# A change to a kernel

A Trainium2 kernel in raw Bass. Each change is traced through the code before it is run; then its result is given, and at the end why.

## The inputs

From the reference program:

~~~python
kernel_name = 'mk_audio_tower_d1_tok_aud1d768_r4_e2d1c7'
~~~

The reference program's inputs, by name, type and shape:

~~~text
x: float32 [64, 20000]
L0_tok_mel_filters: float32 [40, 51]
L0_tok_dct: float32 [13, 40]
L0_tok_w_proj: float32 [13, 192]
L0_tok_b_proj: float32 [192]
L0_attn_Wq: float32 [192, 192]
L0_attn_Wk: float32 [192, 192]
L0_attn_Wv: float32 [192, 192]
L0_attn_Wo: float32 [192, 192]
L0_attn_proj: float32 [64, 16]
L0_ffn_Wqk: float32 [192, 384]
L0_ffn_bqk: float32 [384]
L0_ffn_Wv: float32 [3, 192, 64]
L0_ffn_bv: float32 [3, 64]
L0_ffn_conv_w: float32 [64, 1, 3]
L0_ffn_conv_b: float32 [64]
L0_ffn_glob: float32 [4, 64]
L0_ffn_pos_bias: float32 [64, 64]
L0_ffn_Wg1: float32 [192, 32]
L0_ffn_bg1: float32 [32]
L0_ffn_Wg2: float32 [32, 3]
L0_ffn_bg2: float32 [3]
L0_ffn_Wp: float32 [192, 192]
L0_ffn_bp: float32 [192]
~~~

## The kernel

This version passes the check below. Parts that the changes do not touch are left out, as marked.

~~~python
import itertools
import concourse.bass as bass
from concourse import mybir
from contextlib import ExitStack
BATCH, AUDIO = 64, 20000
FRAME, STEP = 100, 160
S = 1 + (AUDIO - FRAME) // STEP
NFFT = FRAME // 2 + 1
NPOW = FRAME
NMEL, NMFCC, DIM = 40, 13, 192
NY = NMFCC + 1
NL = 3 * NMEL
KP = NL + 2
HW = DIM + NY
HEADS, DH, M = 12, 16, 64
HH = HEADS // 2
# ... lines 17 to 19 left out
SP = S + 1
KT = DIM // 2
G = 4
NG = BATCH // G
LN_EPS = 1e-5
LOG_EPS = 1e-6
LN_1E4 = 9.210340371976184
NEG = -1e30
PAIRS = [(0, 0), (0, 1), (0, 2), (1, 0), (1, 1), (2, 0)]
KY = len(PAIRS) * NY
KB = 3 * HEADS
KZ = KY + KB
ZW = 2 * KZ
def audio_tower(nc, ins, out):
    fp32, bf16, f32r = mybir.dt.float32, mybir.dt.bfloat16, mybir.dt.float32r
    ALU, ACT, AX = mybir.AluOpType, mybir.ActivationFunctionType, mybir.AxisListType.X
    ctx = ExitStack()
    def sb(name, shape, dt=fp32):
        return ctx.enter_context(nc.sbuf_tensor(name, shape, dt))
    def sem(name):
        return ctx.enter_context(nc.semaphore(name))
    with ctx:
        dft = sb("dft", [FRAME, NPOW])
        ident = sb("ident", [128, 128])
        identb = sb("identb", [128, 128], bf16)
        causalb = sb("causalb", [S, NE, S], bf16)
        ones = sb("ones", [128, 128])
        onesb = sb("onesb", [128, 128], bf16)
        bd = sb("bd", [128, 2])
        log_eps = sb("log_eps", [128, 1])
        neg_half = sb("neg_half", [128, G])
        mel2 = sb("mel2", [NPOW, NL])
        pd = sb("pd", [KP, HW])
        pdh = sb("pdh", [KP, HW], f32r)
        pdr = sb("pdr", [KP, HW], f32r)
        less_e = sb("less_e", [KP, 2])
        w_raw = sb("w_raw", [KY, 2 * DIM], bf16)
        w_q0 = sb("w_q0", [KY, HEADS * M], bf16)
        w_qe = sb("w_qe", [KZ, HEADS * M], bf16)
        w_ke = sb("w_ke", [KZ, HEADS * M], bf16)
        w_vo = sb("w_vo", [HH * NY, 2, DIM])
        f_w = sb("f_w", [128, 2, FW])
        f_bvg = sb("f_bvg", [3, DIM + NH])
        f_wh = sb("f_wh", [128, 2, FW], f32r)
        f_wl = sb("f_wl", [128, 2, FW], f32r)
        f_bqk = sb("f_bqk", [128, 3])
        f_bparts = sb("f_bparts", [3, DIM + NH], bf16)
        f_wp = sb("f_wp", [KT + 1, 2, DIM])
        f_wg2 = sb("f_wg2", [S, NE, NH + 1])
        less_b = sb("less_b", [3, 2])
        f_cw = sb("f_cw", [HD, 3])
        f_cb = sb("f_cb", [HD, 1])
        h_all = sb("h_all", [S, BATCH, HW])
        zt_all = sb("zt_all", [S, BATCH, ZW], bf16)
        ysT_all = sb("ysT_all", [KY, BATCH, S], bf16)
        y_all = sb("y_all", [S, BATCH, NY])
        yk_all = sb("yk_all", [S, BATCH, 3, NY + 1], bf16)
        own = ExitStack()
        def tmp(name, shape, dt=fp32):
            return own.enter_context(nc.sbuf_tensor(name, shape, dt))
        heads = tmp("heads", [KB, HEADS * M])
        headsb = tmp("headsb", [KB, HEADS * M], bf16)
        less_q = tmp("less_q", [KZ, 2])
        less_k = tmp("less_k", [KZ, 2])
        blk = tmp("blk", [KT, HH * NY])
        causal = tmp("causal", [S, S])
        dctx = tmp("dctx", [NY, KP])
        wpb = tmp("wpb", [NY, DIM])
        wpc = tmp("wpc", [NY, DIM])
        wrow = tmp("wrow", [NY, 2])
        wpcT = tmp("wpcT", [KT, 2, NY])
        wpcT6 = tmp("wpcT6", [KT, 2, KY])
        wqk_a = tmp("wqk_a", [KT, 2, 2 * DIM])
        wv_a = tmp("wv_a", [KT, 2, DIM])
        wo_a = tmp("wo_a", [KT, 2, DIM])
        projb = tmp("projb", [KT, HH * M])
        a6 = tmp("a6", [KT, 4, KB + KY + KB])
        avT = tmp("avT", [KT, 2, HH * NY])
        part = [[tmp(f"part{p}{i}", [KZ, HH * M], bf16) for i in range(2)] for p in range(2)]
        rest = [tmp(f"rest{i}", [KZ, HH * M]) for i in range(2)]
        bank = [ctx.enter_context(nc.psum_tensor(f"bank{i}", [128, 512], fp32)) for i in range(8)]
        w_in = sem("w_in")
        s_pe, s_act, s_dve, s_pool = sem("s_pe"), sem("s_act"), sem("s_dve"), sem("s_pool")
        first = [
            (wpb[:, :], ins["wpb"]), (dctx[:, :], ins["dctx"]), (ident[:, :], ins["ident"]),
            (wqk_a[:, :, 0:DIM], ins["wq"].rearrange("(t p) n -> p t n", t=2)),
            (wqk_a[:, :, DIM:2 * DIM], ins["wk"].rearrange("(t p) n -> p t n", t=2)),
            (wv_a[:, :, :], ins["wv"].rearrange("(t p) n -> p t n", t=2)),
            (blk[:, :], ins["blk"]), (projb[:, :], ins["projb"]),
            (wo_a[:, :, :], ins["wo"].rearrange("(t p) n -> p t n", t=2)),
            (less_q[:, :], ins["less_q"]), (less_k[:, :], ins["less_k"]), (heads[:, :], ins["heads"]),
        ]
        later = [
            (dft[:, :], ins["dft"]), (mel2[:, :], ins["mel2"]), (pd[:, DIM:HW], ins["dctxT"]), (less_e[:, :], ins["less_e"]),
            (bd[:, :], ins["bd"]), (causal[:, :], ins["causal"]),
            (f_w[:, 0, :], ins["f_w"][0:128, :]), (f_w[0:64, 1, :], ins["f_w"][128:DIM, :]),
            (f_w[64:128, 1, :], ins["f_w"][128:DIM, :]), (f_bqk[:, :], ins["f_bqk"]),
            (f_bvg[:, :], ins["f_bvg"].broadcast_to([3, DIM + NH])),
            (f_wp[0:KT, :, :], ins["f_wp"].rearrange("(t p) n -> p t n", t=2)),
            (f_wp[KT:KT + 1, 1, :], ins["f_bp"]),
            (f_wg2[:, :, :].rearrange("p e n -> p (e n)"), ins["f_wg2"].broadcast_to([S, NE * (NH + 1)])),
            (less_b[:, :], ins["less_b"]), (f_cw[:, :], ins["f_cw"]), (f_cb[:, :], ins["f_cb"]),
        ]
        loads = first + later
        def rep(x, lo, n):
            return a6[:, x, lo:lo + n]
        chunks = [(w_raw, slice(0, 2 * DIM), KY, less_k, [(wpcT6[:, t, :], wqk_a[:, t, :]) for t in range(2)])]
        for half in range(2):
            cols = slice(half * HH * M, (half + 1) * HH * M)
            chunks.append((w_q0, cols, KY, less_k, [(rep(half, KB, KY), projb[:, :])]))
            chunks.append((w_ke, cols, KY, less_k, [(rep(2 + half, KB, KY), projb[:, :])]))
            chunks.append((w_qe, cols, KZ, less_q, [(rep(half, 0, KZ), projb[:, :])]))
        NC = len(chunks)
        c_pe, c_p0, c_x1, c_p1, c_x2 = sem("c_pe"), sem("c_p0"), sem("c_x1"), sem("c_p1"), sem("c_x2")
        heads_b, heads_in = sem("heads_b"), sem("heads_in")
        w_later = sem("w_later")
        def issue(eng, half):
            for n, (dst, src) in enumerate(loads):
                if n % 2 == half:
                    eng.dma_start(dst, src).then_inc(w_in if n < len(first) else w_later, 16)
        with nc.Block() as block:
            @block.sync
            def _(sp):
                issue(sp, 0)
                sp.wait_ge(heads_b, 1)
# ... lines 145 to 151 stand in the diff
                for n in range(NC + 1):
                    if n < NC:
                        rows = chunks[n][2]
                        act.wait_ge(c_pe, n + 1)
                        if n >= 2:
                            act.wait_ge(c_x1, n - 1)
                        nc.scalar.activation(part[0][n % 2][0:rows, :], bank[4 + n % 4][0:rows, 0:HH * M], ACT.Copy)\
                            .then_inc(c_p0, 1)
                    if n > 0:
                        c = n - 1
                        rows = chunks[c][2]
                        act.wait_ge(c_x1, c + 1)
                        if c >= 2:
                            act.wait_ge(c_x2, c - 1)
                        nc.scalar.activation(part[1][c % 2][0:rows, :], rest[c % 2][0:rows, :], ACT.Copy).then_inc(c_p1, 1)
            @block.gpsimd
            def _(pool):
                nc.gpsimd.memset(a6[:, :, :], 0.0).then_inc(s_pool, 1)
                nc.gpsimd.memset(yk_all[:, :, :, :], 0.0).then_inc(s_pool, 1)
                pool.wait_ge(s_pool, 2)
                nc.gpsimd.memset(yk_all[:, :, 0, NY:NY + 1], 1.0)
                nc.gpsimd.memset(onesb[:, :], 1.0)
                nc.gpsimd.memset(ones[:, :], 1.0)
                nc.gpsimd.memset(log_eps[:, :], LOG_EPS)
                nc.gpsimd.memset(neg_half[:, :], -0.5)
                pool.wait_ge(w_in, 16 * len(first))
                nc.gpsimd.tensor_copy(headsb[:, :], heads[:, :]).then_inc(heads_b, 1)
            @block.tensor
            def _(pe):
                pe.wait_ge(w_in, 16 * len(first))
                nc.tensor.matmul(bank[0][0:KP, 0:DIM], dctx[:, :], wpb[:, :], start=True, stop=True)\
                    .then_inc(s_pe, 1)
                pe.wait_ge(s_dve, 1)
                for t in range(2):
# ... lines 186 to 201 left out
                for n, (dst, cols, rows, later_rows, terms) in enumerate(chunks):
                    if n >= 4:
                        pe.wait_ge(c_x1, n - 3)
                    for t, (l, r) in enumerate(terms):
                        last = nc.tensor.matmul(bank[4 + n % 4][0:rows, 0:HH * M], l, r, start=(t == 0),
# ... lines 207 to 209 left out
            def _(dve):
# ... lines 211 to 213 left out
                link(nc.vector.tensor_scalar(wrow[:, 1:2], wrow[:, 0:1], 1.0 / DIM, None, ALU.mult))
                link(nc.vector.tensor_scalar(wpc[:, :], wpb[:, :], wrow[:, 1:2], None, ALU.subtract))
# ... lines 216 to 220 left out
                for t in range(2):
                    link(nc.vector.tensor_copy(
                        wpcT6[:, t, :].rearrange("p (r n) -> p r n", n=NY),
                        wpcT[:, t:t + 1, :].broadcast_to([KT, len(PAIRS), NY])))
# ... lines 225 to 227 left out
                for n in range(4):
                    src = bank[2][0:KT, n * NY:(n + 1) * NY].rearrange("p (r n) -> p r n", r=1)
                    link(nc.vector.tensor_scalar(
                        a6[:, n, KB:KB + KY].rearrange("p (r n) -> p r n", n=NY),
                        src.broadcast_to([KT, len(PAIRS), NY]), 0.5, None, ALU.mult))
                for n in range(2):
                    src = bank[2][0:KT, (4 + n) * NY:(5 + n) * NY].rearrange("p (r n) -> p r n", r=1)
                    link(nc.vector.tensor_tensor(
                        avT[:, n, :].rearrange("p (r n) -> p r n", n=NY),
                        src.broadcast_to([KT, HH, NY]), blk[:, :].rearrange("p (r n) -> p r n", n=NY), ALU.mult))
# ... lines 238 to 241 left out
                for n in range(NC + 1):
                    if n < NC:
# ... lines 244 to 247 left out
                        nc.vector.scalar_tensor_tensor(rest[n % 2][0:rows, :], part[0][n % 2][0:rows, :], later_rows[0:rows, 0:1],
                                                       bank[4 + n % 4][0:rows, 0:HH * M], ALU.mult, ALU.add).then_inc(c_x1, 1)
                    if n > 0:
                        dst, cols, rows, later_rows, _ = chunks[n - 1]
                        dve.wait_ge(c_p1, n)
                        nc.vector.scalar_tensor_tensor(dst[0:rows, cols], part[1][(n - 1) % 2][0:rows, :], later_rows[0:rows, 1:2],
                                                       rest[(n - 1) % 2][0:rows, :], ALU.mult, ALU.add).then_inc(c_x2, 1)
                dve.wait_ge(w_later, 16 * len(later))
                link(nc.vector.tensor_copy(pdh[:, :], pd[:, :]))
                nc.vector.scalar_tensor_tensor(pdr[:, :], pdh[:, :], less_e[:, 1:2], pd[:, :], ALU.mult, ALU.add)
                nc.vector.tensor_copy(identb[:, :], ident[:, :])
                nc.vector.tensor_copy(causalb[:, :, :],
                                      causal[:, :].rearrange("p (e s) -> p e s", e=1).broadcast_to([S, NE, S]))
# ... lines 261 to 273 left out
    for t in range(first * unroll):
        step(t, t % unroll, t // unroll)
    with eng.Fori(first, items // unroll) as i:
        for j in range(unroll):
            step(i * unroll + j, j, i)
    for t in range(items, items + skew):
        step(t, t % unroll, t // unroll)
def there(t, items):
    return not isinstance(t, int) or 0 <= t < items
def wait(eng, s, n):
    if not isinstance(n, int) or n > 0:
        eng.wait_ge(s, n)
COUNTS = itertools.count()
def wait_apart(eng, s, n, *others):
    if isinstance(n, int):
        for x in (*others, (s, n)):
            wait(eng, *x)
        return
    with eng.register(f"count{next(COUNTS)}") as r:
        eng.reg_add(r, n, 0)
        for x in others:
            wait(eng, *x)
        eng.wait_ge(s, 1)
        eng.wait_ge(s, r)
def with_exitstack_sb(phase):
    def run(nc, sem, *rest):
        with ExitStack() as own:
            phase(nc, lambda name, shape, dt=mybir.dt.float32: own.enter_context(nc.sbuf_tensor(name, shape, dt)),
                  sem, *rest)
    return run
@with_exitstack_sb
def tokens(nc, sb, sem, bank, ins, out, v):
    fp32, bf16, f32r = mybir.dt.float32, mybir.dt.bfloat16, mybir.dt.float32r
    ALU, ACT = mybir.AluOpType, mybir.ActivationFunctionType
    ident, identb, dft, mel2, pdr, less_e, ones = (
# ... lines 309 to 314 stand in the diff
    xT = [sb(f"xT{i}", [FRAME, T]) for i in range(2)]
    power = [sb(f"power{i}", [NPOW, T]) for i in range(2)]
    logE = [sb(f"logE{i}", [NL, G, S]) for i in range(2)]
    logEh = [sb(f"logEh{i}", [NL, G, S], f32r) for i in range(2)]
    logEp = [sb(f"logEp{i}", [KP, G, SP], f32r) for i in range(2)]
    stats = [sb(f"stats{i}", [S, G, 6]) for i in range(2)]
    mv = [sb(f"mv{i}", [S, G, 2]) for i in range(2)]
    vare = [sb(f"vare{i}", [S, G]) for i in range(2)]
    rstd = [sb(f"rstd{i}", [S, G]) for i in range(2)]
    yrest = sb("yrest", [S, G, NY])
    bp0, bp1 = sb("bp0", [3, DIM + NH], bf16), sb("bp1", [3, DIM + NH], bf16)
    brest = sb("brest", [3, DIM + NH])
    x_in = [sem(f"x_in{i}") for i in range(2)]
    p_xT, p_dft, p_mel, p_hy, p_ysT = (sem(n) for n in ("p_xT", "p_dft", "p_mel", "p_hy", "p_ysT"))
    a_xT, a_pow, a_log, a_h = (sem(n) for n in ("a_xT", "a_pow", "a_log", "a_h"))
    d_stat, d_y, d_ysT, d_var, d_aggr, d_log = (sem(n) for n in ("d_stat", "d_y", "d_ysT", "d_var", "d_aggr", "d_log"))
    g_rstd, g_yk = sem("g_rstd"), sem("g_yk")
    B_XT, B_DFT, B_MEL, B_HY, B_YST = bank[0], bank[1], bank[2], bank[3:5], bank[5]
    SKEW = 7
    frames = ins["x"].rearrange("b (f s) -> f b s", s=STEP)
    def gsl(t):
        return bass.ds(t * G, G)
    with nc.Block() as block:
        @block.sync
        def _(sp):
            def step(t, j, i):
                if there(t, NG):
# ... lines 342 to 347 stand in the diff
                if there(t, NG):
                    wait(pe, x_in[j], (t - j) * 8 + 16)
                    wait(pe, a_xT, t)
                    for b in range(G):
                        last = nc.tensor.transpose(B_XT[0:FRAME, b * S:(b + 1) * S], xg[j][:, b, :], ident[0:S, 0:S])
                    last.then_inc(p_xT, 1)
                if there(t - 1, NG):
                    wait(pe, a_xT, t)
                    wait(pe, a_pow, t - 1)
                    nc.tensor.matmul(B_DFT[0:NPOW, 0:T], dft[:, :], xT[1 - j][:, :], start=True, stop=True)\
                        .then_inc(p_dft, 1)
                if there(t - 2, NG):
                    wait(pe, a_pow, t - 1)
                    wait(pe, a_log, t - 2)
                    nc.tensor.matmul(B_MEL[0:NL, 0:T], mel2[:, :], power[j][:, :], start=True, stop=True)\
                        .then_inc(p_mel, 1)
                if there(t - 3, NG):
                    wait(pe, d_log, t - 2)
                    wait(pe, a_h, t - 3)
                    for b in range(G):
                        last = nc.tensor.matmul(B_HY[b // 2][0:S, (b % 2) * HW:(b % 2 + 1) * HW],
                                                logEp[1 - j][:, b, 0:S], pdr[:, :], start=True, stop=True)
                    last.then_inc(p_hy, 1)
                if there(t - 6, NG):
                    wait(pe, d_y, 5 * (t - 5))
                    wait(pe, d_ysT, t - 6)
                    for b in range(G):
                        last = nc.tensor.matmul(B_YST[0:KY, b * S:(b + 1) * S], zt_all[:, (t - 6) * G + b, KB:KB + KY],
                                                identb[0:S, 0:S], start=True, stop=True)
                    last.then_inc(p_ysT, 1)
            pipeline(pe, step, NG, 2, SKEW)
        @block.scalar
        def _(act):
            def step(t, j, i):
                if there(t, NG):
# ... lines 383 to 385 left out
                if there(t - 1, NG):
                    wait(act, p_dft, t)
                    wait(act, p_mel, t - 2)
                    nc.scalar.activation(power[1 - j][:, :], B_DFT[0:NPOW, 0:T], ACT.Square).then_inc(a_pow, 1)
                if there(t - 2, NG):
                    wait(act, p_mel, t - 1)
                    wait(act, d_log, t - 3)
                    for x in (logE, logEh):
                        last = nc.scalar.activation(x[j][:, :, :], B_MEL[0:NL, 0:T].rearrange("p (b s) -> p b s", b=G), ACT.Ln,
                                                    bias=log_eps[0:NL, :])
                    last.then_inc(a_log, 1)
                if there(t - 3, NG):
                    wait(act, p_hy, t - 2)
                    for half in range(2):
                        last = nc.scalar.activation(
                            h_all[:, bass.ds((t - 3) * G + 2 * half, 2), :],
                            B_HY[half][0:S, 0:2 * HW].rearrange("p (b n) -> p b n", b=2), ACT.Copy)
                    last.then_inc(a_h, 1)
            pipeline(act, step, NG, 2, SKEW)
        @block.gpsimd
        def _(pool):
            def step(t, j, i):
                if there(t - 4, NG):
                    u = j
                    wait_apart(pool, d_var, t - 3)
                    nc.gpsimd.tensor_tensor(rstd[u][:, :], vare[u][:, :], neg_half[0:S, :], ALU.pow).then_inc(g_rstd, 1)
                if there(t - 6, NG):
                    z = zt_all[:, gsl(t - 6), KB:KB + KY].rearrange("p b (r n) -> p b r n", n=NY)
                    wait_apart(pool, d_y, 5 * (t - 5))
                    nc.gpsimd.tensor_copy(yk_all[:, gsl(t - 6), :, 0:NY], z[:, :, 1::2, :]).then_inc(g_yk, 1)
            pipeline(pool, step, NG, 2, SKEW)
        @block.vector
        def _(dve):
            def step(t, j, i):
                u = 1 - j
                if there(t - 3, NG):
                    wait(dve, a_log, t - 2)
# ... lines 423 to 462 stand in the diff
                    logEp[i][:, :, :], ones[0:KP, 0:SP].rearrange("p (b s) -> p b s", b=1).broadcast_to([KP, G, SP])))
            link(nc.vector.tensor_copy(f_wh[:, :, :], f_w[:, :, :]))
            link(nc.vector.tensor_tensor(f_wl[:, :, :], f_w[:, :, :], f_wh[:, :, :], ALU.subtract))
            link(nc.vector.tensor_copy(bp0[:, :], f_bvg[:, :]))
            link(nc.vector.scalar_tensor_tensor(brest[:, :], bp0[:, :], less_b[:, 0:1], f_bvg[:, :], ALU.mult, ALU.add))
            link(nc.vector.tensor_copy(bp1[:, :], brest[:, :]))
            link(nc.vector.scalar_tensor_tensor(f_bparts[:, :], bp1[:, :], less_b[:, 1:2], brest[:, :], ALU.mult, ALU.add))
            pipeline(dve, step, NG, 2, SKEW)
@with_exitstack_sb
def attention(nc, sb, sem, bank, ins, out, v):
    fp32, bf16 = mybir.dt.float32, mybir.dt.bfloat16
    ALU, ACT, AX = mybir.AluOpType, mybir.ActivationFunctionType, mybir.AxisListType.X
    ident, identb, ones = v["ident"], v["identb"], v["ones"]
    w_raw, w_q0, w_qe, w_ke, w_vo = v["w_raw"], v["w_q0"], v["w_qe"], v["w_ke"], v["w_vo"]
    h_all, zt_all, ysT_all, yk_all, onesb, bd = (v[n] for n in ("h_all", "zt_all", "ysT_all", "yk_all", "onesb", "bd"))
    f16 = mybir.dt.float16
    HALF = HH * M
    R1 = NY + 1
    mx_all = sb("mx_all", [S, BATCH, 2 * HEADS])
    dg_all = sb("dg_all", [S, BATCH, 2 * HEADS])
    mxk = sb("mxk", [S, G * HEADS])
    stab = sb("stab", [G * HEADS, 1])
    stabd = sb("stabd", [G * HEADS, G * HEADS])
    off0 = sb("off0", [S, G, 2 * HEADS])
    off = sb("off", [S, G, 2, HEADS])
    orest = sb("orest", [S, G, 2, HEADS])
    sq = [sb(f"sq{i}", [S, 2 * DIM]) for i in range(2)]
    zT = [sb(f"zT{i}", [KZ, 2, S], bf16) for i in range(2)]
    kf = [sb(f"kf{i}", [S, HEADS * M]) for i in range(2)]
    kh = [sb(f"kh{i}", [S, HEADS * M], f16) for i in range(2)]
    kl = [sb(f"kl{i}", [S, HEADS * M], f16) for i in range(2)]
    qf = [sb(f"qf{i}", [128, HH, S]) for i in range(2)]
    qh = [sb(f"qh{i}", [128, HH, 128], f16) for i in range(4)]
    ql = [sb(f"ql{i}", [128, HH, 128], f16) for i in range(4)]
    csum = sb("csum", [128, HH * R1])
    cbd = [sb(f"cbd{i}", [128, HH, 2, R1]) for i in range(2)]
    crest = [sb(f"crest{i}", [128, HH, 2, R1]) for i in range(2)]
    cpart = [[sb(f"cpart{p}{i}", [128, HH, 2, R1], bf16) for p in range(3)] for i in range(4)]
    rden = [sb(f"rden{i}", [S, HEADS]) for i in range(2)]
    rn = [sb(f"rn{i}", [S, HEADS * NY]) for i in range(2)]
    rnT = [sb(f"rnT{i}", [HH * NY, 2, S]) for i in range(2)]
    names = ["raw", "dash", "mxT", "stab", "z", "ek", "eq", "ctx", "num", "numT", "proj"]
    p = {n: sem(f"p_{n}") for n in names}
    a = {n: sem(f"a_{n}") for n in ("sq", "ek", "eq", "z", "c1", "c2", "numT")}
    d = {n: sem(f"d_{n}") for n in ("dg", "max", "mxk", "stab", "off", "csum", "cbd", "crest", "ql", "rden", "num", "h")}
    g = {n: sem(f"g_{n}") for n in ("kl", "ql", "c3", "off", "zero")}
    B_RAW, B_M, B_X, B_T, B_C, B_R = bank[0], bank[1:3], bank[3:5], bank[5], bank[6], bank[7]
    QD = 3
    Z, KQ, CT, NU, TR, PR = 6, 7, 8, 10, 11, 12
    with nc.Block() as block:
        @block.tensor
        def _(pe):
            pe.wait_ge(g["zero"], 8)
            def dash(t, c):
                w = (w_q0, w_ke)[c // 2]
                wait(pe, d["max"], 4 * t + c - 1)
                nc.tensor.matmul(B_M[c % 2][0:S, 0:HALF], ysT_all[:, t, :], w[0:KY, (c % 2) * HALF:(c % 2 + 1) * HALF],
# ... lines 520 to 531 stand in the diff
                    for half in range(2):
                        wait(pe, a["eq"], 2 * b - 1 + half)
                        nc.tensor.matmul(B_X[half][0:S, 0:HALF], zT[(j - KQ) % 2][:, 1, :],
                                         w_ke[:, half * HALF:(half + 1) * HALF], start=True, stop=True)\
                            .then_inc(p["ek"], 1)
                b = t - Z
                if there(b, BATCH):
                    wait(pe, g["off"], b - (j - Z) % G + G)
                    wait(pe, a["z"], b)
                    if j == 0 and there(t - 4, BATCH):
                        wait(pe, d["stab"], 2 * i - 1)
                    if j == 1 and there(t - 5, BATCH):
                        wait(pe, d["off"], 3 * i)
                    for n, lo in enumerate((0, KB)):
                        last = nc.tensor.matmul(B_T[0:KZ, n * S:(n + 1) * S], zt_all[:, b, lo:lo + KZ], identb[0:S, 0:S],
                                                start=True, stop=True)
                    last.then_inc(p["z"], 1)
                if there(t, BATCH):
                    dash(t, 2)
                    dash(t, 3)
                b = t - CT
                if there(b, BATCH):
                    wait(pe, g["kl"], b + 1)
                    wait(pe, a["numT"], b - 3)
                    y = yk_all[:, bass.ds(b, 1), :, :].rearrange("p b r n -> p b (r n)")
                    nc.tensor.matmul(B_C[:, 0:HH * 3 * R1], onesb[0:S, :], y.broadcast_to([S, HH, 3 * R1]),
                                     start=True, stop=False, skip_group_check=True)
                    for n in range(HH):
                        for x in (kh, kl):
                            last = nc.tensor.matmul(B_C[:, n * 3 * R1:(n + 1) * 3 * R1],
                                                    x[(j - CT) % 2][:, n * 128:(n + 1) * 128], y[:, 0, :],
                                                    start=False, stop=(x is kl), skip_group_check=True)
                    last.then_inc(p["ctx"], 1)
                b = t - KQ
                if there(b, BATCH):
# ... lines 567 to 610 left out
                if j == 3 and there(t, BATCH):
# ... lines 612 to 614 left out
                    nc.tensor.transpose(B_T[0:G * HEADS, 0:S], mxk[:, :], ident[0:S, 0:S]).then_inc(p["mxT"], 1)
                if j == 0 and there(t - 4, BATCH):
# ... lines 617 to 619 left out
                    nc.tensor.matmul(B_T[0:S, 0:G * HEADS], ones[0:G * HEADS, 0:S], stabd[:, :], start=True, stop=True)\
# ... lines 621 to 668 left out
        def _(dve):
            def step(t, j, i):
                if j == 0 and there(t - 4, BATCH):
                    wait(dve, p["mxT"], i)
                    nc.vector.reduce_max(stab[:, :], B_T[0:G * HEADS, 0:S], AX).then_inc(d["stab"], 1)
                    wait(dve, d["stab"], 2 * i - 1)
                    nc.vector.tensor_scalar(stabd[:, :], ident[0:G * HEADS, 0:G * HEADS], stab[:, 0:1], None, ALU.mult)\
                        .then_inc(d["stab"], 1)
                if j == 1 and there(t - 5, BATCH):
                    grp = bass.ds(t - 5, G)
                    wait(dve, g["off"], t - 5)
                    nc.vector.tensor_scalar(off0[:, :, :], dg_all[:, grp, :], -0.5, LN_1E4, ALU.mult, ALU.add)\
                        .then_inc(d["off"], 1)
                    wait(dve, d["off"], 3 * i - 2)
                    nc.vector.tensor_tensor(off[:, :, 0, :], off0[:, :, 0:HEADS], mx_all[:, grp, 0:HEADS], ALU.subtract)\
                        .then_inc(d["off"], 1)
                    wait(dve, p["stab"], i)
                    nc.vector.tensor_tensor(off[:, :, 1, :], off0[:, :, HEADS:2 * HEADS],
                                            B_T[0:S, 0:G * HEADS].rearrange("p (b h) -> p b h", b=G), ALU.subtract)\
                        .then_inc(d["off"], 1)
                b = t - CT - 1
                if there(b, BATCH):
# ... lines 691 to 693 left out
                    nc.vector.tensor_tensor(crest[u][:, :, :, :], cbd[u][:, :, :, :], cpart[(j - CT - 1) % 4][0][:, :, :, :],
                                            ALU.subtract).then_inc(d["crest"], 1)
                if there(t, BATCH):
                    for c in range(4):
                        wait(dve, p["dash"], 4 * t + 1 + c)
                        nc.vector.reduce_max(mx_all[:, t, c * HH:(c + 1) * HH],
                                             B_M[c % 2][0:S, 0:HALF].rearrange("p (h m) -> p h m", m=M), AX)\
# ... lines 701 to 704 left out
                if j == 3 and there(t, BATCH):
                    wait_apart(dve, d["max"], 4 * t + 4)
                    wait(dve, p["mxT"], i)
                    nc.vector.tensor_copy(mxk[:, :].rearrange("p (b h) -> p b h", b=G),
                                          mx_all[:, bass.ds(t - 3, G), HEADS:2 * HEADS]).then_inc(d["mxk"], 1)
                b = t - CT
                if there(b, BATCH):
# ... lines 712 to 717 left out
                    nc.vector.tensor_tensor(cbd[(j - CT) % 2][:, :, :, :],
                                            csum[:, :].rearrange("p (n w r) -> p n w r", n=HH, w=1).broadcast_to([128, HH, 2, R1]),
                                            bd[:, :].rearrange("p (n w r) -> p n w r", n=1, r=1).broadcast_to([128, HH, 2, R1]),
                                            ALU.mult).then_inc(d["cbd"], 1)
                b = t - NU
                if there(b, BATCH):
                    u = (j - NU) % 2
                    num = B_R[0:S, 0:HEADS * R1].rearrange("p (h r) -> p h r", h=HEADS)
# ... lines 726 to 729 left out
                    nc.vector.tensor_tensor(rn[u][:, :].rearrange("p (h r) -> p h r", h=HEADS), num[:, :, 0:NY],
                                            rden[u][:, :].rearrange("p (h r) -> p h r", r=1).broadcast_to([S, HEADS, NY]),
                                            ALU.mult).then_inc(d["num"], 1)
                b = t - KQ
                if there(b, BATCH):
                    wait(dve, a["eq"], 2 * b + 2)
                    wait(dve, p["num"], b - 3)
                    nc.vector.tensor_tensor(ql[(j - KQ) % 4][:, 0:QD, 0:S], qf[(j - KQ) % 2][:, 0:QD, :],
                                            qh[(j - KQ) % 4][:, 0:QD, 0:S], ALU.subtract).then_inc(d["ql"], 1)
                b = t - PR
                if there(b, BATCH):
                    wait(dve, p["proj"], b + 1)
                    nc.vector.tensor_tensor(h_all[:, b, 0:DIM], B_RAW[0:S, 0:DIM], h_all[:, b, 0:DIM], ALU.add)\
# ... lines 743 to 745 left out
        def _(pool):
# ... lines 747 to 749 left out
            def step(t, j, i):
                b = t - CT - 2
                if there(b, BATCH):
                    wait_apart(pool, a["c2"], b + 1, (p["num"], b - 3))
                    nc.gpsimd.tensor_tensor(cpart[(j - CT - 2) % 4][2][:, :, :, :], crest[(j - CT) % 2][:, :, :, :],
                                            cpart[(j - CT - 2) % 4][1][:, :, :, :], ALU.subtract).then_inc(g["c3"], 1)
                if j == 1 and there(t - 5, BATCH):
                    c = t - 5
                    z = zt_all[:, bass.ds(c, G), :].rearrange("p b (w c) -> p b w c", w=2)
                    wait_apart(pool, d["off"], 3 * i)
                    nc.gpsimd.tensor_copy(z[:, :, :, 0:HEADS], off[:, :, :, :]).then_inc(g["off"], 1)
                    wait_apart(pool, g["off"], c + 1)
                    nc.gpsimd.tensor_tensor(orest[:, :, :, :], off[:, :, :, :], z[:, :, :, 0:HEADS], ALU.subtract)\
                        .then_inc(g["off"], 1)
                    wait_apart(pool, g["off"], c + 2)
                    nc.gpsimd.tensor_copy(z[:, :, :, HEADS:2 * HEADS], orest[:, :, :, :]).then_inc(g["off"], 1)
                    wait_apart(pool, g["off"], c + 3)
                    nc.gpsimd.tensor_tensor(z[:, :, :, 2 * HEADS:3 * HEADS], orest[:, :, :, :],
                                            z[:, :, :, HEADS:2 * HEADS], ALU.subtract).then_inc(g["off"], 1)
                b = t - KQ
                if there(b, BATCH):
                    wait_apart(pool, a["ek"], 2 * b + 2, (p["ctx"], b - 1))
                    nc.gpsimd.tensor_tensor(kl[(j - KQ) % 2][:, :], kf[(j - KQ) % 2][:, :], kh[(j - KQ) % 2][:, :],
                                            ALU.subtract).then_inc(g["kl"], 1)
                if there(b, BATCH):
                    wait_apart(pool, a["eq"], 2 * b + 2, (p["num"], b - 3))
                    nc.gpsimd.tensor_tensor(ql[(j - KQ) % 4][:, QD:HH, 0:S], qf[(j - KQ) % 2][:, QD:HH, :],
                                            qh[(j - KQ) % 4][:, QD:HH, 0:S], ALU.subtract).then_inc(g["ql"], 1)
            pipeline(pool, step, BATCH, 4, PR, peel=PR + 1)
@with_exitstack_sb
def ffn(nc, sb, sem, bank, ins, out, v):
# ... lines 781 to 785 left out
    h_all, ones, onesb, f32r = v["h_all"], v["ones"], v["onesb"], mybir.dt.float32r
    V1 = HD + 1
    SCALE = HD ** -0.5
    stats = [sb(f"f_stats{i}", [S, 6]) for i in range(2)]
    mv = [sb(f"f_mv{i}", [S, 2]) for i in range(2)]
    vare = [sb(f"f_vare{i}", [S, 1]) for i in range(2)]
    rstd = [sb(f"f_rstd{i}", [S, 1]) for i in range(2)]
# ... lines 793 to 822 left out
    g = {n: sem(f"fg_{n}") for n in ("set", "rstd", "prod", "gate", "shift", "less", "keep", "kept")}
# ... lines 824 to 832 left out
    with nc.Block() as block:
        @block.sync
        def _(sp):
            def step(t, j, i):
                b = t - OT
                if there(b, BATCH):
                    wait(sp, d["out"], b + 1)
                    sp.dma_start(out[b, :, :], h_all[:, b, 0:DIM]).then_inc(stored, 16)
            pipeline(sp, step, BATCH, 8, OT)
            sp.wait_ge(stored, 16 * BATCH)
# ... lines 843 to 984 left out
        def _(dve):
# ... lines 986 to 990 left out
            def step(t, j, i):
# ... lines 992 to 997 left out
                if there(t, BATCH):
                    nc.vector.bn_stats(stats[u][:, :], h_all[:, t, 0:DIM]).then_inc(d["stat"], 1)
                if there(m, BATCH):
                    wait(dve, d["rden"], m + 1)
                    wait(dve, d["top"], groups(i, j, MT) + 1)
                    nc.vector.tensor_tensor(mixw[um][:, :], rden[um][:, :], top[(j - MT) % 8 // 4][:, (j - MT) % 4, :],
                                            ALU.mult).then_inc(d["mixw"], 1)
                if there(n, BATCH):
                    s = (j - ZT) % 4
                    wait(dve, a["zT"], n + 1)
                    nc.vector.tensor_tensor(zTh[un][0:64, 1, s, 0:S], B_ZT[64:128, S:2 * S], zTh[un][64:128, 1, s, 0:S],
                                            ALU.subtract)
                if there(m, BATCH):
                    wait(dve, p["mixT"], m - 1)
                    wait(dve, d["mixw"], m + 1)
                    nc.vector.tensor_tensor(mixed[um][:, :].rearrange("p (e d) -> p e d", e=NE), mix[:, :, 0:HD],
                                            mixw[um][:, :].rearrange("p (e n) -> p e n", n=1).broadcast_to([S, NE, HD]),
                                            ALU.mult).then_inc(d["mix"], 1)
                if there(n, BATCH):
                    nc.vector.tensor_tensor(zTl[un][:, s, 0:S], B_ZT[:, 0:S], zTh[un][:, 0, s, 0:S],
                                            ALU.subtract).then_inc(d["zT"], 1)
                if there(t, BATCH):
                    wait_apart(dve, d["stat"], t + 1)
                    nc.vector.bn_aggr(mv[u][:, :], stats[u][:, :]).then_inc(d["aggr"], 1)
# ... lines 1022 to 1025 left out
                if there(t, BATCH):
                    wait(dve, g["rstd"], t - 1)
                    wait(dve, d["aggr"], t + 1)
                    nc.vector.tensor_scalar(vare[u][:, :], mv[u][:, 1:2], LN_EPS, None, ALU.add).then_inc(d["var"], 1)
                if there(r, BATCH):
                    wait(dve, p["probT"], r - 1)
                    wait(dve, d["smax"], r + 1)
                    nc.vector.tensor_tensor(prob[ur][:, :, :], src,
                                            smax[ur][:, :].rearrange("p (e n) -> p e n", n=1).broadcast_to([S, NE, S]),
                                            ALU.subtract).then_inc(d["prob"], 1)
                b = t - ZS
                if there(b, BATCH):
                    u = (j - ZS) % 2
                    wait(dve, g["rstd"], b + 1)
                    wait(dve, p["zT"], b - 1)
                    nc.vector.tensor_scalar(z[u][:, :], h_all[:, b, 0:DIM], mv[u][:, 0:1], rstd[u][:, 0:1],
                                            ALU.subtract, ALU.mult).then_inc(d["z"], 1)
                b = t - CV
                if (j - CV) % 4 == 0 and there(b, BATCH):
# ... lines 1045 to 1048 left out
                    nc.vector.tensor_scalar(y, x[:, :, 1:S + 1], f_cw[:, 1:2], f_cb[:, 0:1], ALU.mult, ALU.add)\
                        .then_inc(d["conv"], 1)
                    wait(dve, d["conv"], 3 * c + 1)
                    nc.vector.scalar_tensor_tensor(y, x[:, :, 0:S], f_cw[:, 0:1], y,
                                                   ALU.mult, ALU.add).then_inc(d["conv"], 1)
                    wait(dve, d["conv"], 3 * c + 2)
                    nc.vector.scalar_tensor_tensor(y, x[:, :, 2:S + 2], f_cw[:, 2:3], y,
                                                   ALU.mult, ALU.add).then_inc(d["conv"], 1)
                b = t - LG
                if (j - LG) % 4 == 0 and there(b, BATCH):
# ... lines 1059 to 1065 left out
                    nc.vector.tensor_tensor(lexp[:, :, :], logit[:, :, :], col(lmax[:, :]).broadcast_to([S, G, NE]), ALU.subtract)\
# ... lines 1067 to 1076 left out
                if (j - LG - 3) % 4 == 0 and there(b, BATCH):
# ... lines 1078 to 1083 left out
                    nc.vector.tensor_tensor(top[u][:, :, :], keep[:, :, :], col(grec[:, :]).broadcast_to([S, G, NE]), ALU.mult)\
                        .then_inc(d["top"], 1)
                b = t - OT
                if there(b, BATCH):
                    wait(dve, p["out"], b + 1)
                    nc.vector.tensor_tensor(h_all[:, b, 0:DIM], B_OUT[0:S, 0:DIM], h_all[:, b, 0:DIM], ALU.add)\
# ... lines 1090 to 1092 left out
        def _(pool):
# ... lines 1094 to 1106 left out
            def step(t, j, i):
                b = t - LG
                if (j - LG) % 4 == 0 and there(b, BATCH):
                    c, u = groups(i, j, LG), (j - LG) % 8 // 4
                    wait_apart(pool, a["hid"], b + 4, (d["logit"], c))
                    nc.gpsimd.tensor_tensor(
                        gprod[:, :, :, :],
                        hid[u][:, :, :].rearrange("p b (e n) -> p b e n", e=1).broadcast_to([S, G, NE, NH + 1]),
                        f_wg2[:, :, :].rearrange("p (b e) n -> p b e n", b=1).broadcast_to([S, G, NE, NH + 1]),
                        ALU.mult).then_inc(g["prod"], 1)
                b = t
                if there(b, BATCH):
# ... lines 1119 to 1121 left out
                    nc.gpsimd.tensor_tensor(rstd[u][:, :], vare[u][:, :], neg_half[0:S, 0:1], ALU.pow).then_inc(g["rstd"], 1)
                b = t - LG - 1
                if (j - LG - 1) % 4 == 0 and there(b, BATCH):
                    c = groups(i, j, LG + 1)
                    wait_apart(pool, d["lrec"], c + 1)
                    nc.gpsimd.tensor_tensor(gate[:, :, :], lexp[:, :, :], col(lrec[:, :]).broadcast_to([S, G, NE]), ALU.mult)\
                        .then_inc(g["gate"], 1)
                    wait_apart(pool, g["gate"], c + 1)
                    nc.gpsimd.tensor_tensor(gexp[:, :, :], gate[:, :, :], col(lrec[:, :]).broadcast_to([S, G, NE]), ALU.subtract)\
                        .then_inc(g["shift"], 1)
                    nc.gpsimd.tensor_tensor(less[:, :, 0:2], gate[:, :, 0:1].broadcast_to([S, G, 2]), gate[:, :, 1:3],
                                            ALU.subtract).then_inc(g["less"], 1)
                    nc.gpsimd.tensor_tensor(less[:, :, 2], gate[:, :, 1], gate[:, :, 2], ALU.subtract).then_inc(g["less"], 1)
# ... lines 1135 to 1137 left out
                    nc.gpsimd.tensor_tensor(drop[:, :, 0], less[:, :, 0], less[:, :, 1], ALU.mult).then_inc(g["less"], 1)
                    nc.gpsimd.tensor_tensor(both[:, :], less[:, :, 0], less[:, :, 2], ALU.mult).then_inc(g["less"], 1)
                    wait_apart(pool, g["less"], 6 * c + 5)
                    nc.gpsimd.tensor_tensor(drop[:, :, 1], less[:, :, 2], both[:, :], ALU.subtract).then_inc(g["less"], 1)
                b = t - LG - 2
                if (j - LG - 2) % 4 == 0 and there(b, BATCH):
# ... lines 1144 to 1146 left out
                    nc.gpsimd.tensor_scalar(keep[:, :, 0:2], drop[:, :, :], -1.0, 1.0, ALU.mult, ALU.add).then_inc(g["keep"], 1)
# ... lines 1148 to 1150 left out
                    nc.gpsimd.tensor_tensor(keep[:, :, :], keep[:, :, :], gexp[:, :, :], ALU.mult).then_inc(g["kept"], 1)
# ... lines 1152 to 1154 left out
def kernel(**inputs):
# ... lines 1156 to 1165 left out
    heads = np.tile(np.arange(HEADS)[:, None] == np.arange(HEADS * M)[None, :] // M, (3, 1)).astype(f32)
    less_q, less_k = np.zeros((KZ, 2), f32), np.zeros((KZ, 2), f32)
    for i, (_, w) in enumerate(PAIRS):
        less_q[KB + i * NY:KB + (i + 1) * NY, 0:w] = -1.0
# ... lines 1170 to 1173 left out
    consts = {
# ... lines 1175 to 1178 left out
        "bd": (np.arange(128)[:, None] // M == np.arange(2)[None, :]).astype(f32),
# ... lines 1180 to 1186 left out
    projb = np.zeros((KT, HH * M), f32)
    for h in range(HH):
        projb[h * DH:(h + 1) * DH, h * M:(h + 1) * M] = pre("attn_proj").T
    order = [0, 1, 3, 4, 2, 5]
# ... lines 1191 to 1213 left out
~~~

## The check

Each version is built for the chip and then run in the instruction-level simulator with its race detector on. The run must end, and the outputs must be finite and agree with the reference within bounds. A version can fail by a data race, a semaphore race, a deadlock, NaN or inf, wrong values, a read of memory that it has not written, or a refusal by the build. The simulator fills memory that was never written with NaN and refuses most reads of bytes that still belong to an earlier tile.

## Change 1, to the kernel above

~~~diff
--- before.py
+++ after.py
@@ -145,7 +145,6 @@
                 sp.dma_start(w_ke[KY:KZ, :], headsb[:, :]).then_inc(heads_in, 16)
                 sp.wait_ge(c_x2, NC)
                 sp.dma_start(w_qe[0:KB, :], headsb[:, :]).then_inc(heads_in, 16)
-                sp.wait_ge(heads_in, 32)
             @block.scalar
             def _(act):
                 issue(act, 1)
@@ -309,6 +308,7 @@
         v[n] for n in ("ident", "identb", "dft", "mel2", "pdr", "less_e", "ones"))
     h_all, zt_all, ysT_all, y_all, yk_all = v["h_all"], v["zt_all"], v["ysT_all"], v["y_all"], v["yk_all"]
     log_eps, neg_half = v["log_eps"], v["neg_half"]
+    heads_in = v["heads_in"]
     f_w, f_wh, f_wl, f_bvg, f_bparts, less_b = (v[n] for n in ("f_w", "f_wh", "f_wl", "f_bvg", "f_bparts", "less_b"))
     T = G * S
     xg = [sb(f"xg{i}", [S, G, FRAME]) for i in range(2)]
@@ -342,6 +342,7 @@
                     wait(sp, p_xT, t - 1)
                     sp.dma_start(xg[j][:, :, :], frames[:, gsl(t), 0:FRAME]).then_inc(x_in[j], 16)
             pipeline(sp, step, NG, 2, 0, peel=2)
+            sp.wait_ge(heads_in, 32)
         @block.tensor
         def _(pe):
             def step(t, j, i):
@@ -423,40 +424,53 @@
                     wait(dve, p_hy, t - 4)
                     nc.vector.scalar_tensor_tensor(logEp[u][0:NL, :, 0:S], logEh[u][:, :, :], less_e[0:NL, 0:1],
                                                    logE[u][:, :, :], ALU.mult, ALU.add).then_inc(d_log, 1)
-                if there(t - 4, NG):
-                    wait(dve, a_h, t - 3)
-                    for b in range(G):
-                        last = nc.vector.bn_stats(stats[j][:, b, :], h_all[:, (t - 4) * G + b, 0:DIM])
-                    last.then_inc(d_stat, 1)
-                    wait_apart(dve, d_stat, t - 3)
+                v, c = t - 4, t - 5
+                if there(c, NG):
+                    y = y_all[:, gsl(c), :]
+                    y4 = y_all[:, gsl(c), :].rearrange("p b (r n) -> p b r n", r=1)
+                    r4 = yrest[:, :, :].rearrange("p b (r n) -> p b r n", r=1)
+                    z = zt_all[:, gsl(c), KB:KB + KY].rearrange("p b (r n) -> p b r n", n=NY)
+                def moments(b):
+                    return nc.vector.bn_stats(stats[j][:, b, :], h_all[:, v * G + b, 0:DIM])
+                if there(v, NG):
+                    wait(dve, a_h, v + 1)
+                    moments(0)
+                if there(c, NG):
+                    wait(dve, g_rstd, c + 1)
+                    nc.vector.tensor_tensor(y, h_all[:, gsl(c), DIM:HW],
+                                            rstd[1 - j][:, :].rearrange("p (b n) -> p b n", n=1).broadcast_to([S, G, NY]),
+                                            ALU.mult).then_inc(d_y, 1)
+                if there(v, NG):
+                    moments(1)
+                if there(c, NG):
+                    wait(dve, d_y, 5 * c + 1)
+                    nc.vector.tensor_copy(z[:, :, 0:3, :], y4.broadcast_to([S, G, 3, NY])).then_inc(d_y, 1)
+                if there(v, NG):
+                    moments(2)
+                if there(c, NG):
+                    wait(dve, d_y, 5 * c + 2)
+                    nc.vector.tensor_tensor(yrest[:, :, :], y, z[:, :, 0, :], ALU.subtract).then_inc(d_y, 1)
+                if there(v, NG):
+                    moments(3).then_inc(d_stat, 1)
+                if there(c, NG):
+                    wait(dve, d_y, 5 * c + 3)
+                    nc.vector.tensor_copy(z[:, :, 3:5, :], r4.broadcast_to([S, G, 2, NY])).then_inc(d_y, 1)
+                if there(v, NG):
+                    wait_apart(dve, d_stat, v + 1)
                     for b in range(G):
                         last = nc.vector.bn_aggr(mv[j][:, b, :], stats[j][:, b, :])
                     last.then_inc(d_aggr, 1)
-                    wait(dve, d_aggr, t - 3)
-                    wait(dve, g_rstd, t - 5)
+                if there(c, NG):
+                    wait(dve, d_y, 5 * c + 4)
+                    nc.vector.tensor_tensor(z[:, :, 5, :], yrest[:, :, :], z[:, :, 3, :], ALU.subtract).then_inc(d_y, 1)
+                if there(v, NG):
+                    wait(dve, d_aggr, v + 1)
+                    wait(dve, g_rstd, v - 1)
                     nc.vector.tensor_scalar(vare[j][:, :], mv[j][:, :, 1], LN_EPS, None, ALU.add).then_inc(d_var, 1)
                 if there(t - 6, NG):
                     wait(dve, p_ysT, t - 5)
                     nc.vector.tensor_copy(ysT_all[:, gsl(t - 6), :],
                                           B_YST[0:KY, 0:T].rearrange("p (b n) -> p b n", b=G)).then_inc(d_ysT, 1)
-                if there(t - 5, NG):
-                    c = t - 5
-                    y = y_all[:, gsl(c), :]
-                    z = zt_all[:, gsl(c), KB:KB + KY].rearrange("p b (r n) -> p b r n", n=NY)
-                    wait(dve, g_rstd, c + 1)
-                    nc.vector.tensor_tensor(y, h_all[:, gsl(c), DIM:HW],
-                                            rstd[1 - j][:, :].rearrange("p (b n) -> p b n", n=1).broadcast_to([S, G, NY]),
-                                            ALU.mult).then_inc(d_y, 1)
-                    wait(dve, d_y, 5 * c + 1)
-                    y4 = y_all[:, gsl(c), :].rearrange("p b (r n) -> p b r n", r=1)
-                    nc.vector.tensor_copy(z[:, :, 0:3, :], y4.broadcast_to([S, G, 3, NY])).then_inc(d_y, 1)
-                    wait(dve, d_y, 5 * c + 2)
-                    nc.vector.tensor_tensor(yrest[:, :, :], y, z[:, :, 0, :], ALU.subtract).then_inc(d_y, 1)
-                    wait(dve, d_y, 5 * c + 3)
-                    r4 = yrest[:, :, :].rearrange("p b (r n) -> p b r n", r=1)
-                    nc.vector.tensor_copy(z[:, :, 3:5, :], r4.broadcast_to([S, G, 2, NY])).then_inc(d_y, 1)
-                    wait(dve, d_y, 5 * c + 4)
-                    nc.vector.tensor_tensor(z[:, :, 5, :], yrest[:, :, :], z[:, :, 3, :], ALU.subtract).then_inc(d_y, 1)
             link = Chain(dve, sem("f_parts"))
             for i in range(2):
                 link(nc.vector.tensor_copy(
@@ -520,12 +534,12 @@
                                  start=True, stop=True).then_inc(p["dash"], 1)
             def step(t, j, i):
                 if there(t, BATCH):
+                    dash(t, 0)
+                    dash(t, 1)
                     wait(pe, a["sq"], t)
                     wait(pe, d["h"], t - PR)
                     nc.tensor.matmul(B_RAW[0:S, 0:2 * DIM], ysT_all[:, t, :], w_raw[:, :], start=True, stop=True)\
                         .then_inc(p["raw"], 1)
-                    dash(t, 0)
-                    dash(t, 1)
                 b = t - KQ
                 if there(b, BATCH):
                     wait(pe, a["z"], b + 1)
~~~

### Trace

1. Hunks, in order.
 - Setup `sp`: `sp.wait_ge(heads_in, 32)` goes. It covered two DMAs from `headsb` into `w_ke[KY:KZ]` and `w_qe[0:KB]`.
 - `tokens`: `heads_in = v["heads_in"]` is added.
 - `tokens` `sp`: the wait on 32 now stands after the pipeline that loads `xg`.
 - `tokens` `dve`: the `bn_stats` calls of item t-4 are interleaved with the five `d_y` operations of item t-5. Touched: `stats`, `mv`, `vare`, `y_all`, `yrest`, `zt_all`, `d_stat`, `d_aggr`, `d_var`, `d_y`.
 - `attention` `pe`: `dash(t, 0)` and `dash(t, 1)` now come before the `B_RAW` matmul. Touched: banks 0, 1 and 2, `a["sq"]`, `d["h"]`, `d["max"]`.

2. DVE interleaving, names. `v, c = t - 4, t - 5` makes `v` local to `step`. `moments` closes over that `v`, and the outer `v[...]` lookups have already run. At t=4, v=0 and c=-1, so only the moments run. At t=5, v=1 and c=0, and both run. At t=20 (NG=16), v=16 and c=15, so only the `c` part runs. `y`, `z`, `y4` and `r4` are set under the same guard that uses them. Nothing is unbound.

3. DVE counts. Is `stats` complete at `bn_aggr`? `moments(3).then_inc(d_stat, 1)` is last of four on a strict FIFO engine, and `wait_apart(dve, d_stat, v + 1)` precedes the aggregate. At v=1 the value is 2, which is right. For `d_y` at c=0 the five increments run 1 to 5, with waits 1, 2, 3 and 4 before operations two to five. At c=1 the waits are 6 to 9. `yrest` is overwritten only after a wait for 5*c+2, which includes the previous item's fifth increment. These close.

4. DVE buffers across engines. At t=5, `rstd[1 - j]` with j=1 is `rstd[0]`; Pool wrote it for item 0 at its t=4, where j=0. The wait `g_rstd` ≥ c+1 = 1 covers it. Pool needs `d_var` ≥ 1, produced in DVE's step 4, so DVE does not wait on its own later work. `vare[j]` is still guarded by `g_rstd` ≥ v-1. At t=6, PE and Pool need `d_y` ≥ 5, finished in DVE's step 5. The hunk is sound.

5. PE reorder, banks. For t=1, `dash(1, 0)` waits for `d["max"]` ≥ 3, so the reduce of `dash(0, 2)` has left bank 1. `dash(1, 1)` waits for ≥ 4, so bank 2 is free. The raw matmul keeps its waits on `a["sq"]` and `d["h"]`. Bank reuse holds.

6. PE reorder, progress. Could a new cycle arise? `dash(t, 1)` waits for `d["max"]` ≥ 4t, the last reduce of item t-1 on DVE, which depends on `p["dash"]` = 4t. That was issued in PE step t-1 by `dash(t-1, 3)`. So both moved calls depend only on DVE finishing item t-1's maxima, which needs no raw matmul of item t. By the printed lines no cycle forms. The ScalarE order and some DVE waits are left out, so nothing further is claimed.

7. The new name. `v["heads_in"]` depends on how `v` is made, among left-out lines 261 to 273. The diff does not change them, and `heads_in` is a local of `audio_tower` beside the other names. No failure can be rested on this.

8. The moved wait, destination side. `w_ke[KY:KZ]` and `w_qe[0:KB]` are read by `attention`. `sp.wait_ge(heads_in, 32)` still comes before the end of the `tokens` block. Both DMAs contribute 16 and the wait needs all 32, so no partial count can satisfy it. The destination side closes.

9. The moved wait, source side. Who owns `headsb`? It is `headsb = tmp("headsb", [KB, HEADS * M], bf16)`, allocated on `own`, not on `ctx`. Everything on `own` is setup scratch, kept apart so its space can be given to later phases; the closing line itself is left out. The removed wait was the only one in the block that waited for the DMAs' completion, and hence for their reads of `headsb`. `c_x2` orders only the writes into `w_qe` before the DMA; nothing else in setup waits for `heads_in`.

10. Where do later tensors land? On `own`, `heads` takes 768 × 4 = 3072 bytes and `headsb` the next 1536, so offsets 3072 to 4608 from the start of the scratch. With S=125, G=4 and T=500, `tokens` takes `xg0` at 0 to 1600, `xg1` at 1600 to 3200, and `xT0` at 3200 to 5200, if the freed space is reused from its start. `xg1` and `xT0` then overlap `headsb` on partitions 0 to 35.

11. Is the overlap ordered? The DMA into `w_qe[0:KB]` is issued only after `c_x2` ≥ NC, with NC = 7, late in setup. In `tokens`, `sp` starts with `xg0` and `xg1`, whose writes wait only for `p_xT` of earlier items. At t=1, `wait(sp, p_xT, 0)` is no wait. The same queue does not help: the Trainium skill's DMA page states that two DMAs on one engine or queue are not ordered, and only the completion semaphore is. ACT then writes `xT0` after the first transpose, which depends on `x_in[0]`, not on `heads_in`. `x_in[0]` reaching 16 does not show that the whole of the earlier copy is complete.

12. Could the end of the block order it? An engine barrier synchronises instruction streams. The skill's DMA page says completion is not FIFO per issuing engine and that landing is known by the full count. The kernel's own final `sp.wait_ge(stored, 16 * BATCH)` shows that completion is awaited explicitly. So the `headsb` read and the writes to `xg1` and `xT0` are left unordered until `heads_in` is waited on after all 16 loads.

13. Forecast. The DVE and PE changes trace clean where printed. The fault met first is the scratch `headsb`, still being read by the setup DMA while the next phase writes memory recycled from `own`. The remaining doubt lies in the left-out allocation and release lines. The expected failure is a data race in `tokens`.

Verdict before the run: it fails with a data race (chance of passing: 25 in 100).

### Result

The version failed with a data race.

~~~text
RaceCondition: Single-core race (core 0)
WRITE(xg1) without proper synchronization with prior op READ(headsb) that updates heads_in to 32, but this WRITE only waited on heads_in >= 0. Both are SDMA packets (numbered per (queue, engine) ring, over the whole run, in the order their producers registered them): prior is packets on HWDGE queue of SP (qSPDynamicHW) engines 0,1,2,3,4,5,6,7,8,9,10,11 (#16 on engine 0); current is packets on HWDGE queue of SP (qSPDynamicHW) engines 0,1,2,3,4 (#18 on engine 0): the two DMAs spray these bytes over their engines differently (or the simulator does not know which engine moves which byte of one of  [cut]
Prior Instruction I-70 :  SP DMACopy wait:S[c_x2]>=7 out=[dt.bfloat16@w_qe_set:[[768, 36], [1, 768]]] in=[dt.bfloat16@headsb_set:[[768, 36], [1, 768]]] queue=qSPDynamicHW mode=Copy oob_is_err=True cce_op=AluOpType.bypass single_packet=False ant_dge_precooked=False  update:S[heads_in]+=16
Current Instruction I-270 :  SP DMACopy out=[dt.float32@xg1_set:[[400, 125], [100, 4], [1, 100]]] in=[dt.float32@in_x_set+80000:[[160, 125], [20000, 4], [1, 100]]] queue=qSPDynamicHW mode=Copy oob_is_err=True cce_op=AluOpType.bypass single_packet=False ant_dge_precooked=True  update:S[x_in1]+=16
~~~

## Trying a fix

Steps 9 to 11 found it: I-70 still reads `headsb` when I-270 writes `xg1`, with `heads_in` awaited only to 0. Both recycled writers need 32: `sp` before `xg1`, ACT before `xT0`. Waiting there needs no lasting 1536 bytes and leaves the `xg0` load free.

~~~diff
--- before.py
+++ after.py
@@ -341,4 +341,6 @@
                 if there(t, NG):
                     wait(sp, p_xT, t - 1)
+                    if j == 1:
+                        sp.wait_ge(heads_in, 32)
                     sp.dma_start(xg[j][:, :, :], frames[:, gsl(t), 0:FRAME]).then_inc(x_in[j], 16)
             pipeline(sp, step, NG, 2, 0, peel=2)
@@ -403,4 +405,5 @@
                             B_HY[half][0:S, 0:2 * HW].rearrange("p (b n) -> p b n", b=2), ACT.Copy)
                     last.then_inc(a_h, 1)
+            act.wait_ge(heads_in, 32)
             pipeline(act, step, NG, 2, SKEW)
         @block.gpsimd
~~~

By the sizes in step 10, `headsb` at 3072 to 4608 meets only `xg1` and `xT0`, and each writer now waits for both copies. The two setup DMAs do not depend on `tokens`, so these waits should form no cycle, and no space is added. The risks are a different layout behind the left-out release lines, and a second fault in the DVE or PE reorder that this race hid. Both look less likely than a pass. Chance of passing: 82 in 100.

The patched version passed the check.

The pass confirms that waits on `heads_in` before the overlapping writes close the race; the patched version was not run on a chip. The patch cures the fault. ACT as the writer of `xT0` is a likely reading of left-out lines, and no run tested that wait alone. Given up is part of the overlap: the `xg1` load and ACT's pipeline start after both copies. Allocating `headsb` with `sb` is another place to mend.

## Why change 1 failed

The deciding rule is the Trainium skill's DMA page: within one engine's queue a completed descriptor shows that earlier ones have finished reading, but nothing orders DMAs across the 16 engines, over which these two are spread differently. Waiting for the full count of the completion semaphore orders them. Before the change, `sp` awaited both copies inside the setup block, before any load of `tokens`. On a chip the write could put frame data into `w_qe` rows (not run); the skill page leaves that order open, so it is not only the checker's objection.

The trace in hindsight. The forecast was right. Steps 9 to 11 decided it. Step 11's conclusion holds, but its reason about the same queue is too broad for this case: within one ring, a later packet's write does come after an earlier packet's read. What leaves this write after a read unordered is that the two DMAs are spread over the engines differently. Step 9's release of `own` and step 10's layout rested on left-out lines, marked with "if the freed space is reused"; the message settles both for `xg1`. The `xT0` overlap of step 10 was not named by the message and its writer is left out; the patched version makes ACT wait all the same. Step 7's doubt is settled: `v["heads_in"]` resolved, since the build produced I-270. Steps 2 to 6 cleared the DVE and PE reorders, which the patched version keeps and which passed with it.

To carry over. When a DMA completion wait is moved later across the end of a scratch scope, check the source buffer as well as the destination: if its bytes are reused, each write of the next phase over those bytes must be ordered after the copy's read, here by that semaphore.
